# A change to a kernel

A Trainium2 kernel in raw Bass. Each change is traced through the code before it is run; then its result is given, and at the end why.

## The kernel

This version passes the check below. Parts that the changes do not touch are left out, as marked.

~~~python
from contextlib import ExitStack
import numpy as np
import concourse.bass as bass
from concourse import mybir
F32 = mybir.dt.float32
F16 = mybir.dt.float16
I32 = mybir.dt.int32
I8 = mybir.dt.int8
ALU = mybir.AluOpType
ACT = mybir.ActivationFunctionType
AX = mybir.AxisListType
ALL_MAX = bass.bass_isa.ReduceOp.max
P = 128
QUAD = 32
BANK = 512
# ... lines 16 to 52 left out
assert all(hi + lo == step for hi, lo, step in zip(EARLY_HI, EARLY_LO, EARLY_STEPS))
class Count:
    def __init__(self, sem):
        self.sem, self.base, self.off = sem, 0, 0
# ... lines 57 to 63 left out
def layer(nc, x, wq, bq, wk, bk, wv, bv, w1, w2, w3, out):
    TOK, E = x.shape[-2:]
    FF = w1.shape[0]
    HD = QUAD
    HEADS = E // HD
    C = E // P
    T = TOK // P
    SB = TOK // BANK
    ST_BLOCK = BANK // P
    FT = FF // P
    REST = FF - FT * P
    NB = E // BLOCK
    HALVES = E // BANK
    GROUP = 2
# ... lines 78 to 81 left out
    with ExitStack() as whole:
        def sem(name):
            return whole.enter_context(nc.semaphore(name))
        def keep(name, shape, dt=F32):
            return whole.enter_context(nc.sbuf_tensor(name, shape, dt))
        bank = whole.enter_context(nc.psum_tensor("bank", [P, 8, BANK], F32))
# ... lines 88 to 131 left out
def attention(nc, g):
    C, T, E, NB, FT, REST, HEADS, HD, ST_BLOCK = (g[k] for k in "C T E NB FT REST HEADS HD ST_BLOCK".split())
    bank, ident, sem = g["bank"], g["ident"], g["sem"]
# ... lines 135 to 143 left out
    with ExitStack() as mine:
        def sb(name, shape, dt=F32):
            return mine.enter_context(nc.sbuf_tensor(name, shape, dt))
        wT_hi = sb("wT_hi", [P, 3, C, E], F16)
        wT_lo = sb("wT_lo", [P, 3, C, E], F16)
# ... lines 149 to 156 left out
        with nc.sbuf_tensor("w_raw0", [P, C, E], F32) as w_raw0:
# ... lines 158 to 160 left out
        xT_hi = sb("xT_hi", [P, 2, C, P], F16)
        xT_lo = sb("xT_lo", [P, 2, C, P], F16)
# ... lines 163 to 193 left out
        def moments(dve, rows, part, mv, ve, ready):
            for h in range(2):
                last = nc.vector.bn_stats(part[:, h], rows[:, h * BANK:(h + 1) * BANK])
            seq.mark(last)
# ... lines 198 to 212 left out
        def turn(rows, done, to=TURN):
            for h in range(2):
                for c in range(4 * h, 4 * h + 4):
                    last = nc.tensor.transpose(bank[:, to + h, (c % 4) * P:(c % 4 + 1) * P], rows[:, c * P:(c + 1) * P], ident[:])
                last.then_inc(done, 1)
        def split_hi(act, n, hi, turned, hi_done, at=TURN):
            for h in range(2):
                act.wait_ge(turned, 2 * n + h + 1)
                nc.scalar.activation(hi[:, 4 * h:4 * h + 4].rearrange("p c s -> p (c s)"), bank[:, at + h],
                                     ACT.Copy, scale=X_SCALE).then_inc(hi_done, 1)
# ... lines 223 to 229 left out
        PAIRS = C // 2
        PART = C // LOADS
# ... lines 232 to 238 left out
        def pair_of(n):
            g, i = divmod(n, PAIRS)
            m, half = divmod(g, 2)
            return g, m, (slice(None), m, slice(2 * i, 2 * i + 2), slice(half * BANK, half * BANK + BANK))
        def pair_banks(n):
            return bank[:, n % SLOTS * 2:n % SLOTS * 2 + 2]
        with (nc.sbuf_tensor("w_raw1", [P, C, E], F32) as w_raw1, nc.sbuf_tensor("w_raw2", [P, C, E], F32) as w_raw2,
# ... lines 246 to 249 left out
            def part_of(g, j):
                return w_raw[g // 2][:, (g % 2 * GROUP_PARTS + j) * PART:(g % 2 * GROUP_PARTS + j + 1) * PART].rearrange("p t d -> p (t d)")
# ... lines 252 to 254 left out
            def _(sp):
                for m in range(3):
                    rows = w_qkv[m].rearrange("(t p) d -> p t d", p=P)
                    for k in range(LOADS):
                        part = slice(k * PART, (k + 1) * PART)
# ... lines 260 to 263 left out
                for m in range(3):
                    sp.dma_start(bias[:, m], b_qkv[m].rearrange("(o n) -> o n", o=1).to_broadcast([P, E])).then_inc(bias_in, 16)
# ... lines 266 to 282 left out
            def _(dve):
                def look(g):
                    for j in BY_VECTOR[g]:
                        wait_part(dve, g, j)
                        nc.vector.tensor_reduce(part_max[:, g, j:j + 1], part_of(g, j), AX.X, ALU.max,
# ... lines 288 to 314 left out
                for n in range(GROUPS * PAIRS):
                    g, m, dst = pair_of(n)
# ... lines 317 to 320 left out
                    nc.vector.scalar_tensor_tensor(wT_lo[dst], pair_banks(n), w_scale[:, g:g + 1], wT_hi[dst],
# ... lines 322 to 338 left out
            def _(act):
                def look(at):
# ... lines 341 to 344 left out
                    nc.scalar.activation(w_abs[:], part_of(g, j), ACT.Abs, accum_out=part_max[:, g, j:j + 1]).then_inc(w_summed, 1)
                looked = 0
                for n in range(GROUPS * PAIRS):
                    g, m, dst = pair_of(n)
# ... lines 349 to 354 left out
                    nc.scalar.activation(wT_hi[dst], pair_banks(n), ACT.Copy, scale=w_scale[:, g:g + 1]).then_inc(w_hi_done, 1)
                split_hi(act, 0, xT_hi[:, 0], x_turned, x_hi_done, X_TURN)
            @block.tensor
            def _(pe):
                def square_lo(n):
                    _, m, (_, _, cs, cols) = pair_of(n)
                    for c in range(cs.start, cs.stop):
                        for at in range(cols.start, cols.stop, P):
                            lo = wT_lo[:, m, c, at:at + P]
                            end = n == GROUPS * PAIRS - 1 and c + 1 == cs.stop and at + P == cols.stop
# ... lines 365 to 375 left out
                for n in range(GROUPS * PAIRS):
# ... lines 377 to 380 left out
                    for c in range(2):
                        for j in range(GROUP_PARTS):
                            if i == 0 and c == 0:
                                wait_part(pe, g, j)
                            last = nc.tensor.transpose(pair_banks(n)[:, c, j * P:(j + 1) * P],
                                                       w_raw[m][:, g % 2 * GROUP_PARTS + j, (2 * i + c) * P:(2 * i + c + 1) * P], ident[:])
                    last.then_inc(w_turned, 1)
# ... lines 388 to 407 left out
        x2_hi = sb("x2_hi", [P, C, P], F16)
        x2_lo = sb("x2_lo", [P, C, P], F16)
# ... lines 410 to 450 left out
        quadrants = [slice(a * QUAD, (a + 1) * QUAD) for a in range(P // QUAD)]
# ... lines 452 to 467 left out
        assert FT == 2 + 3 * LOOP + 1 and REST
        def looks(n, u, it):
# ... lines 470 to 476 left out
            return [(j // 3, j % 3, j, P if j < 3 * FT else REST, (j + 1 - first) % 2, (5, 4)[(j + 1 - first) % 2] * LOOP + 3 + (j - first) // 2 + 1, 1)
                    for j in range(first, first + 6)] if n == T - 2 else []
        def sync(sp, feed):
            def load_ff(tile, m, j, rows, slot, times, behind):
# ... lines 481 to 486 left out
                else:
                    sp.dma_start(ff_raw[:, slot, 0:C * rows].rearrange("p (t h) -> p t h", t=C),
# ... lines 489 to 575 left out
        def vector(dve, feed):
            def evacuate(n, u, it, m, h):
                i = 2 * m + h
                cols = slice(h * BANK, (h + 1) * BANK)
# ... lines 580 to 584 left out
                nc.vector.scalar_tensor_tensor(qkv[:, m % 2, cols], bank[:, (6 * u + i) % PROJ_RING], un_scale[:, i:i + 1],
                                               bias[:, m, cols], ALU.mult, ALU.add).then_inc(evacuated, 1)
            def look_at(tile, m, j, rows, slot, times, behind):
                dve.wait_ge(ff_in[slot], 16 * times)
                if m < 2:
                    part, blocks = slice(0, rows), NB
                else:
                    part, blocks = slice(0, P), C * rows // BLOCK
# ... lines 593 to 598 left out
            def step(n, u, it, project=True, normalize=True, attend=True, end=True, feed=None):
# ... lines 600 to 663 left out
                if it is not None:
                    assert seq.off == MARKS
                    if u == 1:
                        seq.at(before_loop + LOOP * 2 * MARKS)
            def weigh(n):
                dve.wait_ge(context_done, n + 1)
                seq.wait(dve)
                nc.vector.tensor_tensor(probs[:], context, inv_sum[:].unsqueeze(2).to_broadcast([P, QUAD, HD]),
# ... lines 672 to 683 left out
            def center(n):
# ... lines 685 to 687 left out
                nc.vector.tensor_tensor(probs[:], scores, row_max[:].unsqueeze(2).to_broadcast([P, QUAD, HEADS]),
# ... lines 689 to 738 left out
        def scalar(act, feed):
            def place(diag, compact, done):
                for rows in quadrants:
                    last = nc.scalar.activation(diag[rows, :, rows], compact[rows].rearrange("p (t h) -> p t h", h=HEADS), ACT.Copy)
                last.then_inc(done, 1)
# ... lines 744 to 786 left out
        def tensor(pe, feed_program):
            def project_one(n, u, it, m, with_lo, between=None, late=False):
                for h in range(2):
                    i = 2 * m + h
                    to = bank[:, (6 * u + i) % PROJ_RING]
                    cols = slice(h * BANK, (h + 1) * BANK)
# ... lines 793 to 795 left out
                    for c in range(C):
                        passes.append((xT_hi[:, u, c], wT_hi[:, m, c, cols]))
                        if with_lo:
                            passes.append((xT_hi[:, u, c], wT_lo[:, m, c, cols]))
                        passes.append((xT_lo[:, u, c], wT_hi[:, m, c, cols]))
# ... lines 801 to 809 left out
            def step(n, u, it, project=True, normalize=True, attend=True, end=True, feed=None,
                         with_lo=False):
                def score(first, last):
                    score_part(n, end, first, last)
                def mix(first, last):
                    mix_part(n, first, last)
# ... lines 816 to 833 left out
            def score_part(n, end, first, last):
# ... lines 835 to 839 left out
                for t in range(first, last):
                    ins = nc.tensor.matmul(scores[:, t], q_diag[:, t], kT[:, t], start=True, stop=True)
                if last == QUAD:
                    ins.then_inc(scores_done, 1)
            def mix_part(n, first, last):
# ... lines 845 to 847 left out
                for t in range(first, last):
                    ins = nc.tensor.matmul(context[:, t], p_diag[:, t], vT[:, t], start=True, stop=True)
                if last == QUAD:
# ... lines 851 to 854 left out
            def tail(feed):
                def score(first, last):
                    score_part(T, True, first, last)
                def mix(first, last):
                    mix_part(T, first, last)
# ... lines 860 to 886 left out
def feed_forward(nc, g):
    C, T, E, NB, FT, REST, SB, HALVES, GROUP, ST_BLOCK = (g[k] for k in "C T E NB FT REST SB HALVES GROUP ST_BLOCK".split())
    bank, ident, sem = g["bank"], g["ident"], g["sem"]
# ... lines 890 to 896 left out
    DOWN_SETS = ((DOWN, DOWN + 1), (GATE, UP), (GATE + 1, UP + 1))
    SLOTS = 3
    ROUNDS = (FT + 1) // GROUP
    UNIT = ((0, 0), (1, 0), (0, 1), (1, 1), (2, 0), (2, 1), (0, 2), (1, 2), (0, 3))
    AHEAD = 3
    WINDOWS = 6
    STEP_STARTS = (0, 16, 32, 47, 62, 73, 6 * STEPS)
    with ExitStack() as mine:
        def sb(name, shape, dt=F32):
            return mine.enter_context(nc.sbuf_tensor(name, shape, dt))
        inv_absmax = sb("inv_absmax", [P, FT + 1, 3, NB])
        w12T_hi = sb("w12T_hi", [P, 2, 2, C, P], F16)
        w12T_lo = sb("w12T_lo", [P, 2, 2, C, P], F16)
        w3T_hi = sb("w3T_hi", [P, 2, E], F16)
        w3T_lo = sb("w3T_lo", [P, 2, E], F16)
        hT_hi = sb("hT_hi", [P, 2, SB * BANK], F16)
        hidden = sb("hidden", [P, 2, BANK])
        hT_lo = sb("hT_lo", [P, 2, SB * BANK], F16)
        signs = sb("signs", [P, SIGN_RING, E], I8)
        w_nat = sb("w_nat", [P, SLOTS, E])
        half = sb("half", [P, 2, E], F16)
        step_part = sb("step_part", [P, E])
        x2T_hi = sb("x2T_hi", [P, T, C, P], F16)
        x2T_lo = sb("x2T_lo", [P, T, C, P], F16)
        acc = sb("acc", [P, T, E])
        EARLY = 2
        ASIDE = 7
        AHEAD_OF_TURN = 2
        early_slots = [part[:].rearrange("p g (k e) -> p (g k) e", e=E)[:, i]
                       for part in (w3T_hi, w3T_lo, hT_hi, hT_lo) for i in range(part.shape[1] * part.shape[2] // E)]
        early_diag = [part[:, 1].rearrange("p m c s -> p (m c) s") for part in (w12T_hi, w12T_lo)]
        assert len(early_slots) == EARLY_SLOTS
        spare = g["ff_raw"][:, 0]
        squares = spare[:, 0:(FT + 1) * 2 * NB].rearrange("p (t m b) -> p t m b", m=2, b=NB)
        norms = spare[:, (FT + 1) * 2 * NB:][:, 0:(FT + 1) * 2].rearrange("p (t m) -> p t m", m=2)
        norm_prod = spare[:, (FT + 1) * 2 * (NB + 1):][:, 0:FT + 1]
        seq = Count(sem("scale_seq"))
        inv_ready = sem("inv_ready")
        ff_max = sem("ff_max")
        ff_max_all = sem("ff_max_all")
        ff_floor = sem("ff_floor")
        ff_root = sem("ff_root")
        scaled = sem("scaled")
        x2_in = [sem(f"x2_in{b}") for b in range(SB)]
        acc_in = [sem(f"acc_in{b}") for b in range(SB)]
        w_in = [sem(f"ffw_in{i}") for i in range(SLOTS)]
        divided = sem("divided")
        held = sem("held3")
        sign_set = sem("sign_set")
        sign_used = sem("sign_used")
        rounded = sem("rounded")
        stepped = sem("stepped")
        diag_made = sem("diag_made")
        early_sign = sem("early_sign")
        early_over = sem("early_over")
        early_used = sem("early_used")
        step_added = sem("step_added")
        half_hi_done = sem("half_hi_done")
        half_lo_done = sem("half_lo_done")
        w_ready = sem("ffw_ready")
        gate_done = sem("gate_done")
        up_done = sem("up_done")
        silu_done = sem("silu_done")
        hidden_done = [sem("hidden_done0"), sem("hidden_done1")]
        h_hi_done = sem("h_hi_done")
        h_lo_done = [sem("h_lo_done0"), sem("h_lo_done1")]
        down_read = [sem("down_read0"), sem("down_read1")]
# ... lines 964 to 969 stand in the diff
            return (size, E) if m < 2 else (P, C * size)
        def per_block(table, r, v, size):
            m, ahead = UNIT[v]
            rows, cols = rows_of(m, size)
            if size == P:
                part = table[:].rearrange("p t m b -> p (t m b)")[:, bass.ds((r * 2 + ahead) * (3 * NB) + m * NB, NB)]
            else:
                part = table[0:rows, r * 2 + ahead, m, 0:NB] if m < 2 else table[:, r * 2 + ahead, m, 0::P // size]
            return part.unsqueeze(2).to_broadcast([rows, cols // BLOCK, BLOCK])
        def rounds(eng, body):
            body(0, FULL, opening=True)
            with eng.Fori(1, ROUNDS - 2) as r:
                body(r, FULL)
            body(ROUNDS - 2, (P, P, P, REST))
            body(ROUNDS - 1, (P, REST, 0, 0))
        def size_of(v, sizes):
            return sizes[UNIT[v][1]] if v < len(UNIT) else 0
        def steps_of(w, sizes):
            steps = [divmod(at, STEPS) for at in range(STEP_STARTS[w], STEP_STARTS[w + 1])]
            return [(AHEAD + v, k) for v, k in steps if size_of(AHEAD + v, sizes)]
        FULL = (P, P, P, P)
        first_units = [[(v, k) for k in range(STEPS)] for v in range(AHEAD)]
        def portion(steps, i, n):
            return steps[i * len(steps) // n:(i + 1) * len(steps) // n]
        def ring(v, k):
            return (STEPS * v + k) % SIGN_RING
        def free_slot(eng, v, k):
            at = v * LEVELS + k
            if at >= EARLY_SLOTS:
# ... lines 999 to 1004 stand in the diff
            if m < 2 or size == P:
                return tensor[0:rows, slot]
            return tensor[:, slot].rearrange("p (t h) -> p t h", t=C)[:, :, 0:size]
        def codes_of(v, size):
            m, _ = UNIT[v]
            rows, cols = rows_of(m, size)
            if m < 2 or size == P:
                return w_nat[0:rows, v % SLOTS]
            return w_nat[:, v % SLOTS, 0:cols].rearrange("p (t h) -> p t h", t=C)
        def sync(sp):
            def load(r, v, size):
                m, ahead = UNIT[v]
                rows, cols = rows_of(m, size)
                unit, slot = r * 6 + v, v % SLOTS
                first = (r * 2 + ahead) * P
                if v >= SLOTS:
                    sp.wait_ge(half_lo_done, unit - SLOTS + 1)
                    sp.sem_inc(held, 1)
                if m < 2:
                    sp.dma_start(w_nat[0:rows, slot], (w1, w2)[m][bass.ds(first, rows), :]).then_inc(w_in[slot], 16)
                else:
                    sp.dma_start(w_nat[:, slot, 0:cols].rearrange("p (t h) -> p t h", t=C),
                                 w3.rearrange("(t p) h -> p t h", p=P)[:, :, bass.ds(first, size)]).then_inc(w_in[slot], 16)
            def turn(r, v, size, halves=(0, 1)):
                m, ahead = UNIT[v]
                rows, par, unit = rows_of(m, size)[0], ahead % 2, r * 6 + v
                if m < 2:
                    if v >= AHEAD:
                        sp.wait_ge(hidden_done[1], (r * 2 + ahead - 2) * 2 + 3)
                        sp.sem_inc(held, 1)
                    first = size if m == 1 and size < P else 0
                    to = [w[:, par, 0 if first else m, :, first:first + size] for w in (w12T_hi, w12T_lo)]
                else:
                    for h in range(HALVES):
                        sp.wait_ge(down_read[h], r * T + 3)
                        sp.sem_inc(held, 1)
                    to = [w[:, par].rearrange("p (c s) -> p c s", s=P) for w in (w3T_hi, w3T_lo)]
                for i in halves:
                    sp.wait_ge((half_hi_done, half_lo_done)[i], unit + 1)
                    sp.sem_inc(held, 1)
                    sp.dma_start_transpose(to[i], half[0:rows, i]).then_inc(w_ready, 16)
            def body(r, sizes, opening=False):
                for w in range(WINDOWS):
                    v = AHEAD + 1 + w
                    if opening and w == 0:
                        turn(r, AHEAD - 1, P)
                        load_acc(0, 1)
                        continue
                    if w + 1 < WINDOWS and size_of(v, sizes):
                        load(r, v, size_of(v, sizes))
                    elif w + 1 == WINDOWS and sizes[3]:
                        load(r + 1, AHEAD, sizes[3])
                    if size_of(AHEAD + w - 1, sizes):
                        turn(r, AHEAD + w - 1, size_of(AHEAD + w - 1, sizes))
                    if opening and w == 1:
                        load_acc(1, 3)
                    if opening and w == 2:
                        load_acc(3, SB)
            def load_acc(first, last):
                sp.wait_ge(g["x1_out"], 16 * T)
                sp.wait_ge(g["x2_out"], 32 * (T + 1))
                for b in range(first, last):
                    tiles = slice(b * ST_BLOCK, (b + 1) * ST_BLOCK)
                    sp.dma_start(acc[:, tiles], x1_dram.rearrange("(t p) e -> p t e", p=P)[:, tiles]).then_inc(acc_in[b], 16)
            def load_tokens(b):
                tiles = slice(b * ST_BLOCK, (b + 1) * ST_BLOCK)
                for part, dram in ((x2T_hi, x2_hi_dram), (x2T_lo, x2_lo_dram)):
                    sp.dma_start(part[:, tiles].rearrange("p t c s -> p t (c s)"),
                                 dram.rearrange("(t p) f -> p t f", p=P)[:, tiles]).then_inc(x2_in[b], 16)
# ... lines 1074 to 1086 left out
            for b in range(2, SB - 1):
# ... lines 1088 to 1093 left out
            load_tokens(SB - 1)
            rounds(sp, body)
            for st in range(T):
                sp.wait_ge(down_read[0], (ROUNDS - 1) * T + st + 4)
                sp.wait_ge(summed, (ROUNDS - 1) * T + st + 1 + 2)
                sp.dma_start(out_dram[st * P:(st + 1) * P, :], acc[:, st]).then_inc(stored, 16)
            sp.wait_ge(stored, 16 * T)
        def gpsimd(pool):
            def divide(r, v, size):
                m, _ = UNIT[v]
                rows, cols = rows_of(m, size)
                slot = v % SLOTS
                pool.wait_ge(w_in[slot], (r * (6 // SLOTS) + v // SLOTS + 1) * 16)
                part = w_nat[0:rows, slot, 0:cols].rearrange("p (b e) -> p b e", e=BLOCK)
                nc.gpsimd.tensor_tensor(part, part, per_block(inv_absmax, r, v, size), ALU.mult).then_inc(divided, 1)
            def step_apart(r, v, size):
                rows, cols = rows_of(UNIT[v][0], size)
# ... lines 1111 to 1117 left out
                nc.gpsimd.tensor_scalar(step_part[0:rows, 0:cols], w_nat[0:rows, slot, 0:cols], float(BOUNDS[APART]),
                                        2 * HALF_STEP[APART], ALU.is_gt, ALU.mult).then_inc(stepped, 1)
            def times_absmax(r, v, size):
                rows, cols = rows_of(UNIT[v][0], size)
# ... lines 1122 to 1124 left out
                nc.gpsimd.tensor_tensor(w_nat[0:rows, slot, 0:cols], w_nat[0:rows, slot, 0:cols], step_part[0:rows, 0:cols],
                                        ALU.add).then_inc(step_added, 1)
                pool.wait_ge(step_added, unit + 1)
                part = w_nat[0:rows, v % SLOTS, 0:cols].rearrange("p (b e) -> p b e", e=BLOCK)
                nc.gpsimd.tensor_tensor(part, part, per_block(absmax, r, v, size), ALU.mult).then_inc(rounded, 1)
            def low_half(r, v, size):
                pool.wait_ge(half_hi_done, r * 6 + v + 1)
                nc.gpsimd.tensor_tensor(part_of(half, v, size, 1), codes_of(v, size), part_of(half, v, size, 0),
                                        ALU.subtract).then_inc(half_lo_done, 1)
            def hidden_lo(r, p, sb_, rows):
                tile, par = r * 2 + p, sb_ % 2
                cols = slice(sb_ * BANK, (sb_ + 1) * BANK)
                pool.wait_ge(h_hi_done, tile * SB + sb_ + 1)
                nc.gpsimd.tensor_tensor(hT_lo[0:rows, p, cols], hidden[0:rows, par], hT_hi[0:rows, p, cols],
                                        ALU.subtract).then_inc(h_lo_done[par], 1)
            def add_down(r, st):
                pool.wait_ge(acc_in[st // ST_BLOCK], 16)
                pool.wait_ge(down_read[1], r * T + st + 4)
                nc.gpsimd.tensor_tensor(acc[:, st, BANK:], acc[:, st, BANK:], hidden[:, st % 2], ALU.add).then_inc(summed, 1)
# ... lines 1144 to 1157 left out
                    else:
                        for i in range(T // 2):
                            add_down(r, (w - 4) * (T // 2) + i)
                            if w == 4 and i == 1 and size_of(v + 1, sizes):
                                divide(r, v + 1, size_of(v + 1, sizes))
                            if w == 5 and i == 1 and size_of(v, sizes):
                                step_apart(r, v, size_of(v, sizes))
                            if i == T // 4 - 1 and size_of(v - 1, sizes):
                                low_half(r, v - 1, size_of(v - 1, sizes))
                            if w == 5 and i == T // 4 and sizes[3]:
                                divide(r + 1, AHEAD, sizes[3])
                        if size_of(v, sizes):
                            times_absmax(r, v, size_of(v, sizes))
                        if w == 5 and sizes[3]:
                            step_apart(r + 1, AHEAD, sizes[3])
            pool.sem_inc(summed, 2)
            pool.sem_inc(rounded, 1)
            pool.sem_inc(stepped, EARLY)
            pool.sem_inc(step_added, EARLY)
            pool.wait_ge(ff_max, 1)
            nc.gpsimd.partition_all_reduce(top_all[:], top[:], P, ALL_MAX).then_inc(ff_max_all, 1)
            pool.wait_ge(inv_ready, 1)
            divide(0, 0, P)
            pool.wait_ge(ff_floor, 1)
            nc.gpsimd.tensor_tensor(top_all[:, 3:4], pow2[:, 3:4], power[:, 1:2], ALU.pow).then_inc(ff_root, 1)
            divide(0, 1, P)
            pool.wait_ge(early_set, 2 * LEVELS)
            for i in range(2):
                if i == 1:
                    divide(0, 2, P)
                pool.wait_ge(projected, 6 * (T - 1) + 2 + 2 * i)
                nc.gpsimd.tensor_tensor(early_diag[i][:, 0:LEVELS], early_steps[:, i].unsqueeze(2).to_broadcast([P, LEVELS, P]),
                                        ident[:].unsqueeze(1).to_broadcast([P, LEVELS, P]), ALU.mult).then_inc(diag_made, 1)
            yield
            yield
            low_half(0, 0, P)
            step_apart(0, 2, P)
            divide(0, 3, P)
            yield
            low_half(0, 1, P)
            yield
            times_absmax(0, 2, P)
            step_apart(0, 3, P)
            pool.wait_ge(inv_ready, 3)
            rounds(pool, body)
        def scalar(act):
            def compare(r, steps, sizes):
                for v, k in steps:
                    size = size_of(v, sizes)
                    rows, cols = rows_of(UNIT[v][0], size)
                    unit = r * 6 + v
                    if k == 0:
                        act.wait_ge(divided, unit + 1)
                    act.wait_ge(sign_used, unit * STEPS + k + 1)
                    nc.scalar.activation(signs[0:rows, ring(v, k), 0:cols], w_nat[0:rows, v % SLOTS, 0:cols], ACT.Sign,
                                         scale=COMPARE[SUMMED[k]][0], bias=compare_bias[0:rows, SUMMED[k]:SUMMED[k] + 1]).then_inc(sign_set, 1)
            def early_signs(v, first, last):
                for k in range(first, last):
                    if k in EARLY_VECTOR:
                        continue
                    if k == 0:
                        act.wait_ge(divided, v + 1)
                    free_slot(act, v, k)
                    nc.scalar.activation(early_slots[(v * LEVELS + k) % EARLY_SLOTS], w_nat[:, v], ACT.Sign, scale=COMPARE[k][0],
                                         bias=compare_bias[:, k:k + 1]).then_inc(early_sign, 1)
            def high_half(r, v, size):
                unit = r * 6 + v
# ... lines 1225 to 1231 stand in the diff
                act.wait_ge(h_lo_done[par], tile * 2 + sb_ // 2 + 1)
                if p == 0 and sb_ < 2:
                    act.wait_ge(summed, r * T + sb_ + 1)
                nc.scalar.activation(hidden[0:rows, par], bank[0:rows, GATE + par], ACT.Silu,
                                     scale=un_scale[0:rows, 0:1]).then_inc(silu_done, 1)
# ... lines 1237 to 1243 stand in the diff
                    act.wait_ge(h_lo_done[st], (r * 2 + 1) * 2 + 3)
                act.wait_ge(summed, r * T + st + 1)
                nc.scalar.activation(hidden[:, st % 2], down_bank(st, 1), ACT.Copy,
                                     scale=un_scale[:, 2:3]).then_inc(down_read[1], 1)
            def body(r, sizes, opening=False):
                for w in range(WINDOWS):
                    v = AHEAD + w
                    steps, turn = steps_of(w, sizes), size_of(v - 1, sizes)
                    if opening and w < 4:
                        if w == 0:
                            steps = steps[AHEAD_OF_TURN:]
                        silu(r, w // 2, w % 2 * 2, P)
                        if w > 0:
                            hidden_hi(r, (w - 1) // 2, (w - 1) % 2 * 2 + 1, P)
                        compare(r, portion(steps, 0, 4), sizes)
                        high_half(r, v - 1, P)
                        compare(r, portion(steps, 1, 4), sizes)
                        hidden_hi(r, w // 2, w % 2 * 2, P)
                        compare(r, portion(steps, 2, 4), sizes)
                        silu(r, w // 2, w % 2 * 2 + 1, P)
                        compare(r, portion(steps, 3, 4), sizes)
                        continue
                    if w < 4:
                        compare(r, portion(steps, 0, 4), sizes)
                        if w > 0:
                            hidden_hi(r, (w - 1) // 2, (w - 1) % 2 * 2 + 1, sizes[(w - 1) // 2])
                        compare(r, portion(steps, 1, 4), sizes)
                        silu(r, w // 2, w % 2 * 2, sizes[w // 2])
                        if turn:
                            high_half(r, v - 1, turn)
                        compare(r, portion(steps, 2, 4), sizes)
                        hidden_hi(r, w // 2, w % 2 * 2, sizes[w // 2])
                        compare(r, portion(steps, 3, 4), sizes)
                        silu(r, w // 2, w % 2 * 2 + 1, sizes[w // 2])
                        continue
                    tiles = T // 2
                    for i in range(tiles):
                        compare(r, portion(steps, i, tiles), sizes)
                        if w == 4 and i == 1:
                            hidden_hi(r, 1, SB - 1, sizes[1])
                        drain(r, (w - 4) * tiles + i)
                        if i == tiles // 2 - 1 and turn:
                            high_half(r, v - 1, turn)
            early_signs(0, 0, 2)
            yield
            early_signs(0, 2, 5)
            compare(0, first_units[2][:6], FULL)
            yield
            early_signs(0, 5, LEVELS)
            early_signs(1, 0, 2)
            compare(0, first_units[2][6:9], FULL)
            yield
            early_signs(1, 2, 5)
            yield
            high_half(0, 0, P)
            early_signs(1, 5, 10)
            yield
            early_signs(1, 10, LEVELS)
            compare(0, first_units[2][9:], FULL)
            high_half(0, 1, P)
            compare(0, steps_of(0, FULL)[:AHEAD_OF_TURN], FULL)
            yield
            rounds(act, body)
        def vector(dve):
            V = nc.vector
            def sum_steps(r, steps, sizes):
                for v, k in steps:
                    rows, cols = rows_of(UNIT[v][0], size_of(v, sizes))
                    unit = r * 6 + v
                    total = bank[0:rows, SUM:SUM + 2].rearrange("p b n -> p (b n)")[:, 0:cols]
                    dve.wait_ge(sign_set, unit * STEPS + k + 1)
                    part = signs[0:rows, ring(v, k), 0:cols]
                    dve.wait_ge(sign_used, unit * STEPS + SIGN_RING + k)
                    before, to = total, total
                    if v == EARLY and k <= ASIDE:
                        before = step_part[:]
                    if v == EARLY and k < ASIDE:
                        to = step_part[:]
                    if k == STEPS - 1:
                        to = w_nat[0:rows, v % SLOTS, 0:cols]
                        dve.wait_ge(stepped, unit + 1)
                    if k == 0:
                        V.tensor_scalar(to, part, HALF_STEP[SUMMED[0]], -HALF_STEP[APART], ALU.mult, ALU.add).then_inc(sign_used, 1)
                    else:
                        V.scalar_tensor_tensor(to, part, HALF_STEP[SUMMED[k]], before, ALU.mult, ALU.add).then_inc(sign_used, 1)
            def early_compares(v, first, last):
                for k in range(first, last):
                    if k not in EARLY_VECTOR:
                        continue
                    if k == EARLY_VECTOR[0]:
                        dve.wait_ge(divided, v + 1)
                    free_slot(dve, v, k)
                    V.tensor_scalar(early_slots[(v * LEVELS + k) % EARLY_SLOTS], w_nat[:, v], float(BOUNDS[k]), -0.5,
                                    ALU.is_gt, ALU.add).then_inc(early_over, 1)
            def early_codes(v):
                dve.wait_ge(early_used, (v + 1) * LEVELS)
                total = bank[:, SUM + 2 * v:SUM + 2 * v + 2].rearrange("p b n -> p (b n)").rearrange("p (b e) -> p b e", e=BLOCK)
                V.scalar_tensor_tensor(w_nat[:, v].rearrange("p (b e) -> p b e", e=BLOCK), total, 1 / EARLY_GRID, per_block(absmax, 0, v, P),
                                       ALU.mult, ALU.mult).then_inc(rounded, 1)
            def hidden_value(r, p, sb_, rows):
                tile, par = r * 2 + p, sb_ % 2
                dve.wait_ge(silu_done, tile * SB + sb_ + 1)
                if rows == P:
                    dve.wait_ge(up_done, tile * SB + sb_ + 1)
                up = bank[0:rows, UP + par] if rows == P else bank[rows:2 * rows, GATE + par]
                V.scalar_tensor_tensor(hidden[0:rows, par], up, un_scale[0:rows, 1:2], hidden[0:rows, par],
                                       ALU.mult, ALU.mult).then_inc(hidden_done[par], 1)
            def then(ins):
                seq.mark(ins)
                seq.wait(dve)
            def look_at_scales():
# ... lines 1355 to 1360 left out
            def invert(first, last):
                tiles = slice(first, last)
                V.reciprocal(inv_absmax[:, tiles], inv_absmax[:, tiles]).then_inc(inv_ready, 1)
# ... lines 1364 to 1369 left out
            def set_scales():
# ... lines 1371 to 1375 left out
                for m in range(3):
                    last = V.tensor_scalar(absmax[:, :, m], absmax[:, :, m], w_scale[:, m:m + 1], None, ALU.mult)
                last.then_inc(scaled, 1)
# ... lines 1379 to 1382 left out
            def add_down(r, st):
                dve.wait_ge(acc_in[st // ST_BLOCK], 16)
                dve.wait_ge(down_done[0], r * T + st + 1)
                V.scalar_tensor_tensor(acc[:, st, 0:BANK], down_bank(st, 0), un_scale[:, 2:3], acc[:, st, 0:BANK],
                                       ALU.mult, ALU.add).then_inc(down_read[0], 1)
            def body(r, sizes, opening=False):
                for w in range(WINDOWS):
                    steps = steps_of(w, sizes)
                    if opening and w == 0:
# ... lines 1392 to 1396 left out
                        continue
                    if opening and w < 4:
# ... lines 1399 to 1402 left out
                        continue
                    if w < 4:
# ... lines 1405 to 1408 left out
                        continue
                    tiles = T // 2
                    for i in range(tiles):
                        add_down(r, (w - 4) * tiles + i)
                        sum_steps(r, portion(steps, i, tiles), sizes)
            look_at_scales()
            for i in range(2):
                dve.sem_inc(hidden_done[i], 1)
                dve.sem_inc(h_lo_done[i], 1)
                dve.sem_inc(down_read[i], 3)
            dve.sem_inc(sign_used, SIGN_RING + EARLY * STEPS)
            dve.sem_inc(sign_set, EARLY * STEPS)
            yield
            first_reciprocals()
            yield
            floor_scales()
            yield
            set_scales()
            early_compares(0, 0, 5)
            invert(2, FT // 2)
            sum_steps(0, first_units[2][:4], FULL)
            yield
            early_compares(0, 5, 9)
            yield
            early_compares(0, 9, LEVELS)
            yield
            sum_steps(0, first_units[2][4:ASIDE], FULL)
            yield
            early_compares(1, 0, 6)
            yield
            early_codes(0)
            yield
            early_compares(1, 6, LEVELS)
            sum_steps(0, first_units[2][ASIDE:ASIDE + 1], FULL)
            set_un_scales()
            invert(FT // 2, FT + 1)
            yield
            sum_steps(0, first_units[2][ASIDE + 1:ASIDE + 3], FULL)
            yield
            early_codes(1)
            yield
            sum_steps(0, first_units[2][ASIDE + 3:ASIDE + 4], FULL)
            yield
            sum_steps(0, first_units[2][ASIDE + 4:], FULL)
            yield
            rounds(dve, body)
        def tensor(pe):
            hooks = []
            def gate_up(r, p, sb_, rows, part=(0, 1)):
                tile, par = r * 2 + p, sb_ % 2
                toks = slice(sb_ * ST_BLOCK, (sb_ + 1) * ST_BLOCK)
                pe.wait_ge(x2_in[sb_], 32)
                pe.wait_ge(hidden_done[par], tile * 2 + sb_ // 2 + 1)
                if p == 0 and sb_ < 2:
                    for h in range(HALVES):
                        pe.wait_ge(down_read[h], r * T + 1 + sb_)
                if rows < P:
                    products = ((0, GATE, gate_done, 2 * rows),)
                else:
                    products = tuple(((0, GATE, gate_done, P), (1, UP, up_done, P))[m] for m in part)
                for m, to, done, outs in products:
                    if sb_ == 0:
                        units = 2 * p + m + 1 if rows == P else 2 * p + 2
                        pe.wait_ge(w_ready, (r * 6 + units) * 32)
                    dst = bank[0:outs, to + par]
                    for c in range(C):
                        hi, lo = w12T_hi[:, p, m, c, 0:outs], w12T_lo[:, p, m, c, 0:outs]
                        nc.tensor.matmul(dst, hi, x2T_hi[:, toks, c], start=c == 0, stop=False)
                        nc.tensor.matmul(dst, hi, x2T_lo[:, toks, c], start=False, stop=False)
                        last = nc.tensor.matmul(dst, lo, x2T_hi[:, toks, c], start=False, stop=c == C - 1)
                    last.then_inc(done, 1)
            def down(r, st, rows):
                toks = slice(st * P, (st + 1) * P)
# ... lines 1482 to 1487 stand in the diff
                    cols = slice(h * BANK, (h + 1) * BANK)
                    if st >= 3:
                        pe.wait_ge(down_read[h], r * T + st + 1)
                    elif st == 0:
                        pe.wait_ge(down_read[h], r * T + 3)
# ... lines 1493 to 1498 stand in the diff
                    last.then_inc(down_done[h], 1)
            def body(r, sizes, opening=False):
                for w in range(4):
                    if opening and w == 0:
                        gate_up(r, 0, 0, P, (0,))
                        hooks[0]()
                        gate_up(r, 0, 1, P, (0,))
                        gate_up(r, 0, 0, P, (1,))
                        gate_up(r, 0, 1, P, (1,))
                        continue
                    gate_up(r, w // 2, w % 2 * 2, sizes[w // 2])
                    gate_up(r, w // 2, w % 2 * 2 + 1, sizes[w // 2])
                pe.wait_ge(w_ready, (r * 6 + 6) * 32)
                for st in range(T):
                    down(r, st, sizes[0:GROUP])
            def early_sums(v, first, last, between=None):
                signs_before = [sum(i not in EARLY_VECTOR for i in range(k + 1)) for k in range(LEVELS)]
                pe.wait_ge(diag_made, 2)
                for k in range(first, last):
                    signs_here = v * (LEVELS - len(EARLY_VECTOR)) + signs_before[k]
                    if k in EARLY_VECTOR:
                        pe.wait_ge(early_over, v * LEVELS + k + 1 - signs_here)
                    else:
                        pe.wait_ge(early_sign, signs_here)
                    for i in range(2):
                        for h in range(HALVES):
                            done = nc.tensor.matmul(bank[:, SUM + 2 * v + h], early_diag[i][:, k],
                                                        early_slots[(v * LEVELS + k) % EARLY_SLOTS][:, h * BANK:(h + 1) * BANK],
                                                        start=k == 0 and i == 0, stop=k == LEVELS - 1 and i == 1)
                            at, slots = (k - first) * 4 + i * 2 + h, (last - first) * 4
                            if between:
                                between(at * QUAD // slots, (at + 1) * QUAD // slots)
                    done.then_inc(early_used, 1)
            early_sums(0, 0, 2)
            score = yield
            early_sums(0, 2, 7, score)
            early_sums(0, 7, LEVELS)
            early_sums(1, 0, 5)
            mix = yield
            early_sums(1, 5, 10, mix)
            early_sums(1, 10, LEVELS)
            last_turn = yield
            yield
            pe.wait_ge(rounded, EARLY + 1)
            hooks.append(last_turn)
            rounds(pe, body)
        return sync, gpsimd, vector, scalar, tensor
_INS = ["L0_attn_hidden_states", "L0_attn_wq", "L0_attn_bq", "L0_attn_wk", "L0_attn_bk", "L0_attn_wv", "L0_attn_bv",
        "L0_ffn_w1", "L0_ffn_w2", "L0_ffn_w3"]
def kernel(**inputs):
    import concourse.bacc as bacc
    from concourse.bass_utils import run_bass_kernel_spmd
    nc = bacc.Bacc("TRN2", target_bir_lowering=False, num_devices=1)
    arrays, args = {}, []
    for name in _INS:
        a = np.ascontiguousarray(inputs[name])
        arrays[f"in_{name}"] = a
        args.append(nc.dram_tensor(f"in_{name}", a.shape, mybir.dt.from_np(a.dtype), kind="ExternalInput").ap())
    shape = arrays["in_L0_attn_hidden_states"].shape
    out = nc.dram_tensor("out", shape, F32, kind="ExternalOutput").ap()
    layer(nc, *args, out)
    r = run_bass_kernel_spmd(nc, [arrays], core_ids=[0])
    return r.results[0]["out"]
~~~

## The check

Each version is built for the chip and then run in the instruction-level simulator with its race detector on. The run must end, and the outputs must be finite and agree with the reference within bounds. A version can fail by a data race, a semaphore race, a deadlock, NaN or inf, wrong values, a read of memory that it has not written, or a refusal by the build. The simulator fills memory that was never written with NaN and refuses most reads of bytes that still belong to an earlier tile.

## Change 1, to the kernel above

~~~diff
--- before.py
+++ after.py
@@ -964,6 +964,7 @@
         down_done = [sem("down_done0"), sem("down_done1")]
         summed = sem("summed")
         stored = sem("stored")
+        h_doubled = sem("h_doubled")
         def down_bank(st, h):
             return bank[:, DOWN_SETS[st % 3][h]]
         def rows_of(m, size):
@@ -999,6 +1000,7 @@
                 eng.wait_ge(early_used, at - EARLY_SLOTS + 1)
             else:
                 eng.wait_ge(projected, 6 * (T - 1) + (4 if at < 5 else 6))
+        assert 2 * REST == P
         def part_of(tensor, v, size, slot):
             m, _ = UNIT[v]
             rows, cols = rows_of(m, size)
@@ -1225,7 +1227,11 @@
                 act.wait_ge(rounded, unit + 2)
                 if v > 0:
                     act.wait_ge(w_ready, unit * 32)
-                nc.scalar.activation(part_of(half, v, size, 0), codes_of(v, size), ACT.Copy).then_inc(half_hi_done, 1)
+                if UNIT[v][0] == 2 and size == REST:
+                    codes = codes_of(v, size).unsqueeze(2).to_broadcast([P, C, 2, REST])
+                    nc.scalar.activation(half[:, 0].rearrange("p (t i h) -> p t i h", t=C, i=2), codes, ACT.Copy).then_inc(half_hi_done, 1)
+                else:
+                    nc.scalar.activation(part_of(half, v, size, 0), codes_of(v, size), ACT.Copy).then_inc(half_hi_done, 1)
             def silu(r, p, sb_, rows):
                 tile, par = r * 2 + p, sb_ % 2
                 act.wait_ge(gate_done, tile * SB + sb_ + 1)
@@ -1237,7 +1243,10 @@
             def hidden_hi(r, p, sb_, rows):
                 tile, par = r * 2 + p, sb_ % 2
                 act.wait_ge(hidden_done[par], tile * 2 + sb_ // 2 + 2)
-                nc.scalar.activation(hT_hi[0:rows, p, sb_ * BANK:(sb_ + 1) * BANK], hidden[0:rows, par], ACT.Copy).then_inc(h_hi_done, 1)
+                cols = slice(sb_ * BANK, (sb_ + 1) * BANK)
+                nc.scalar.activation(hT_hi[0:rows, p, cols], hidden[0:rows, par], ACT.Copy).then_inc(h_hi_done, 1)
+                if rows == REST:
+                    nc.scalar.activation(hT_lo[REST:2 * REST, p, cols], hidden[0:rows, par], ACT.Copy).then_inc(h_doubled, 1)
             def drain(r, st):
                 act.wait_ge(down_done[1], r * T + st + 1)
                 if st < 2:
@@ -1482,6 +1491,8 @@
                 if st % ST_BLOCK == 0:
                     sb_ = st // ST_BLOCK
                     pe.wait_ge(h_lo_done[sb_ % 2], (r * 2 + 1) * 2 + sb_ // 2 + 2)
+                    if rows[1] == REST:
+                        pe.wait_ge(h_doubled, sb_ + 1)
                 if st in (1, 2):
                     pe.wait_ge(hidden_done[st - 1], (r * 2 + 1) * 2 + 3)
                 for h in range(HALVES):
@@ -1493,6 +1504,10 @@
                     for p in range(GROUP):
                         k = slice(0, rows[p])
                         dst = down_bank(st, h)
+                        if rows[p] == REST:
+                            nc.tensor.matmul(dst, hT_lo[:, p, toks], w3T_hi[:, p, cols], start=p == 0, stop=False)
+                            last = nc.tensor.matmul(dst, hT_hi[k, p, toks], w3T_lo[k, p, cols], start=False, stop=p == GROUP - 1)
+                            continue
                         nc.tensor.matmul(dst, hT_hi[k, p, toks], w3T_hi[k, p, cols], start=p == 0, stop=False)
                         nc.tensor.matmul(dst, hT_hi[k, p, toks], w3T_lo[k, p, cols], start=False, stop=False)
                         last = nc.tensor.matmul(dst, hT_lo[k, p, toks], w3T_hi[k, p, cols], start=False, stop=p == GROUP - 1)
~~~

### Trace

1. Hunks in order.
- New semaphore `h_doubled`.
- New build-time `assert 2 * REST == P`.
- `high_half`: for a w3 unit of size REST, one activation fills all 1024 columns of `half[:, 0]`, each 64-column group written twice.
- `hidden_hi`: for REST rows, a second activation writes `hT_lo[64:128, p, cols]` from `hidden[0:64, par]` and increments `h_doubled`.
- `down`: a wait `h_doubled >= sb_+1` when `rows[1] == REST`.
- `down`: for the REST tile, two matmuls replace three. The first has K=128 over `hT_lo` and `w3T_hi`; the second has K=64 over `hT_hi` and `w3T_lo`.

2. Is the assert true? The passing code reads `bank[rows:2*rows, GATE + par]` and uses `outs = 2 * rows`, so REST is at most 64. `0::P // size` on the NB block table also fits REST=64: C*64=512 columns. The inputs' FF is not printed. REST=32 is not strictly excluded by these lines, but a second half that ends exactly at partition 128 is the natural reading. A small doubt remains; the numbers below use REST=64, E=1024, C=8, T=16, SB=4.

3. Which calls take the new branches? `rounds` gives `(P,P,P,REST)` and then `(P,REST,0,0)`. Units of ahead=3 in round ROUNDS-2 are only v=8, `(0,3)`, with m=0. In the last round v=3 is `(1,1)` and v=5 is `(2,1)` with size REST. So the branch in `high_half` is taken once, at v=5. `hidden_hi` gets REST only for p=1 in the last round, four times. `down` gets `rows=(P, REST)` only in the last round. All three sites agree.

4. Shapes in `high_half`. `codes_of(5, 64)` is `w_nat[:, 2, 0:512]` as [128, 8, 64]. `unsqueeze(2).to_broadcast([P, C, 2, REST])` gives free dims (64,8),(0,2),(1,64). The output is `half[:, 0]` as [128, 8, 2, 64], with 8*2*64=1024=E. That is a partition dim and three free dims on each side, within the 4-D tensor layout that the Trainium skill's SBUF page gives for an operand. The middle zero-step broadcast has a precedent in `ident[:].unsqueeze(1).to_broadcast`. Both are in SBUF, an fp32 read and an fp16 write. Legal.

5. Does `low_half` still see the right values? `part_of(half, 5, 64, 0)` is `[:, :, 0:64]` of the (t h) view with t=8, that is columns t*128..t*128+63. Those are copy i=0 of the new layout. The codes minus the high half stay correct, behind `half_hi_done >= r*6+v+1`.

6. Overwriting columns t*128+64.. of `half[:, 0]`: the last reader is the transpose of unit-1, and `act.wait_ge(w_ready, unit * 32)` covers both its transposes. Its `low_half` was ordered ahead of the low transpose by `half_lo_done`. That hazard is closed by the retained wait.

7. What does the transpose deliver? `to[0] = w3T_hi[:, 1]` viewed (c s), and `half[0:rows, 0]` has rows=P for m=2. Column t*128+q lands on partition q, block t. Partitions 64..127 now hold the same w3 high parts as 0..63. The low transpose carries stale columns to `w3T_lo` partitions 64..127, but the new matmul reads `w3T_lo[k]` with k=0:64. No stale lane enters a sum.

8. Arithmetic: the K=128 product gives lo·w_hi over lanes 0..63 plus hi·w_hi over lanes 64..127. The second adds hi·w_lo. These are the old three terms. The new copy rounds the same fp32 `hidden` to fp16 with ACT Copy, as `hT_hi` does, so the values match. Accumulation flags: p=0 starts at its first matmul; for p=1 `start=p == 0` is False and `stop` falls on the second. `last` is the second, and `last.then_inc(down_done[h], 1)` follows the loop. Correct group.

9. Partition shift in ScalarE: input starts at 0 and output at 64, 64 lanes, both at quadrant starts. The Trainium skill forbids no such shift for ScalarE, and it gives start partition per operand. The kernel's VectorE call reads partition 64 of PSUM and writes partition 0, a similar form though on another engine. The build rule for ScalarE is not printed, a slight risk.

10. Are lanes 64..127 of `hT_lo[:, 1]` all written before the PE reads? d(sb) denotes the doubled copy. d(0) runs at w=2, d(1) and d(2) at w=3, d(3) at w=4, i=1. Each covers 512 tokens. PE waits at st=0,4,8,12 for 1,2,3,4. At st=12 the value 4 is reached after d(3), whose queue predecessor `drain(r,0)` needs only `down_done[1]` for st=0. No cycle arises. One engine increments the semaphore in order, so each threshold has one meaning.

11. Overwrite of `hT_lo[64:128, 1]` against round r-1: its PE readers were issued before `gate_up(r, 1, sb)`. d(sb) waits through `hidden_done[par]`, the vector's `silu_done` wait, and silu's `gate_done` wait. PE matmuls complete in program order, by the skill's TensorE page, so the old reads are over. The old pool write was itself waited on by PE through `h_lo_done`. In the same round the pool writes only `hT_lo[0:rows]`, lanes 0..63, disjoint from 64..127.

12. Who next overwrites `hidden[par]` after d reads it? Queue order on ACT: hi(0), d(0), silu(1), hi(1), d(1), silu(2), hi(2), d(2), silu(3), drain(0), hi(3), d(3), drain(1).
- silu(2) against d(0): hi(1) waited on a vector result that needs silu(1) complete, and silu(1) is behind d(0). Ordered.
- silu(3) against d(1): the same through hi(2) and silu(2).
- drain(0) against d(2), and drain(1) against d(3): `h_lo_done` covers the pool's read, not d's. Both parties are on ScalarE, a strict FIFO by the skill's queue statement. An earlier instruction streams its reads before a later one writes, and this is write-after-read, not the stale read-after-write that the skill warns of for DVE and ACT.
- The vector's write of `hidden[par]` waits `silu_done` of a silu behind d. `place` signals only on its last of four activations, the same use of in-order completion.
Whether the detector demands a semaphore for a same-engine write-after-read is not stated; this is the residual risk.

13. Reads of `w3T_hi[:, p]` at full height: `pe.wait_ge(w_ready, (r * 6 + 6) * 32)` covers unit 5's transposes. One more semaphore among at most 256 raises no visible limit, and no buffer is added.

14. Weighing: no wrong count, shape or missing writer was found. The riskiest new access is the K=128 read of `hT_lo[64:128, 1]`, closed by `pe.wait_ge(h_doubled, sb_ + 1)`, with the duplicated weights behind `w_ready`. Remaining doubts are the drain(1)/d(3) same-engine pair and the shifted ScalarE output. The forecast is that the version passes.

Verdict before the run: it passes the check (chance of passing: 86 in 100).

### Result

The version failed with a data race.

~~~text
RaceCondition: Single-core race (core 0)
WRITE(hidden) without proper synchronization with prior op READ(hidden) which is Activation instruction #1569, but this WRITE is only synchronized with Activation instructions through #1568.
Prior Instruction I-6190 : ACT Activation out=[dt.float16@hT_lo_set+265216:[[4096, 64], [1, 512]]] in=[dt.float32@hidden_set:[[1024, 64], [1, 512]], 0, 1, 0] func=ActivationFunctionType.Copy  update:S[h_doubled]++1
Current Instruction I-6197 : ACT Activation wait:S[summed]>=161 out=[dt.float32@hidden_set:[[1024, 128], [1, 512]]] in=[dt.float32@bank_set+3584:[[4096, 128], [1, 512]], 0, dt.float32@un_scale_set+2:[[4, 128], [1, 1]], 0] func=ActivationFunctionType.Copy  update:S[down_read1]++1
~~~

## Trying a fix

Step 12 named this residual pair. `WRITE(hidden)` I-6197 is `drain(10, 0)` (161 = 10*16+0+1); I-6190, #1569, is `d(2)`. `h_lo_done` reaches only #1568, `hT_hi`'s copy. Copying to `hT_lo` first puts both reads behind `h_hi_done`, mending `drain(1)` against `d(3)` too.

~~~diff
--- before.py
+++ after.py
@@ -1245,7 +1245,7 @@
                 act.wait_ge(hidden_done[par], tile * 2 + sb_ // 2 + 2)
                 cols = slice(sb_ * BANK, (sb_ + 1) * BANK)
-                nc.scalar.activation(hT_hi[0:rows, p, cols], hidden[0:rows, par], ACT.Copy).then_inc(h_hi_done, 1)
                 if rows == REST:
                     nc.scalar.activation(hT_lo[REST:2 * REST, p, cols], hidden[0:rows, par], ACT.Copy).then_inc(h_doubled, 1)
+                nc.scalar.activation(hT_hi[0:rows, p, cols], hidden[0:rows, par], ACT.Copy).then_inc(h_hi_done, 1)
             def drain(r, st):
                 act.wait_ge(down_done[1], r * T + st + 1)
~~~

The increment of `h_hi_done` now follows the doubled copy in ScalarE order, so the pool's wait and its `h_lo_done` carry both reads to `drain`. No count changes, and the copy needs nothing from `hT_hi` or the pool, so no cycle arises. The remaining risk is a fault not reached before the stop: the PE's full-height reads of `hT_lo` and `w3T_hi` for later token tiles, or the final values. The trace's counts support both, so passing is likely. Chance of passing: 92 in 100.

The patched version passed the check.

The pass confirms that the reordered copies satisfy the race check and that the values hold; the patched version was not run on a chip. The patch cures the fault and keeps the change whole. With it, the pool's low part for the REST tile can start only after the doubled copy. The `h_doubled` wait in `down` is now implied by `h_lo_done`, so it could go; no run tested that.

## Why change 1 failed

The message decides the rule: when both are compute instructions on ScalarE, a write after a read still needs a wait that carries the read's completion, or an explicit drain between them. Before the change, the `hT_hi` copy was ScalarE's last reader of `hidden`, and `h_hi_done`, the pool and `h_lo_done` carried it to `drain`. On a chip, ScalarE's queue is strict FIFO by the Trainium skill's PSUM page and `silu` stands between `d(2)` and `drain(0)`, so harm from the reported pair looks unlikely, though not settled; no ScalarE instruction stands between `d(3)` and `drain(1)`.

The trace in hindsight. Step 12 reached the exact pair, argued from issue order that it was safe, and left only a residual risk. It wrote "`h_lo_done` covers the pool's read, not d's", then relied on "Both parties are on ScalarE, a strict FIFO". It left open whether the race check accepts issue order for a write after a read, and the verdict counted on it; the message shows that the check does not. The `place` analogy concerns completion signals, not a later write over an earlier read.

The printed code gave the warning: `drain` waits on `h_lo_done[st]` before overwriting `hidden`. Step 12 itself found semaphore chains for silu(2) and silu(3) and none for the two drains.

Of the two drain pairs, step 14 kept only drain(1)/d(3) as a doubt, although drain(0)/d(2) comes first. Step 10's statement that `drain(r,0)` needs only `down_done[1]` is incomplete, since `drain` also waits for `h_lo_done[0]` and `summed`; its conclusion that no cycle arises stands. The failing version lacks a chain for d(3) too, though no run reported that pair; the patched version puts both reads ahead of the increment of `h_hi_done`.

Step 9's doubt about the shifted output did not stop the build or the run of the patched version. The message's 64 rows confirm step 2's REST=64.

To carry over. When a second compute reader of a reused buffer is added behind an existing reader, trace every later overwrite, same engine included, to a wait that carries the new read's completion or to an explicit drain between them; a chain that starts at the older reader's increment does not cover an instruction issued after it.
